# Feed-forward block: paced gathers of the down-projection rows, with one arrival semaphore per group of four blocks

A Trainium2 kernel in raw Bass, reviewed for correctness before it was run.

## The reference

~~~python
import numpy as np
import jax
import jax.numpy as jnp
def _softmax(x, axis=-1):
    return jax.nn.softmax(x, axis=axis)
def _gelu(x):
    return jax.nn.gelu(x, approximate=True)
def _silu(x):
    return jax.nn.silu(x)
def _sigmoid(x):
    return jax.nn.sigmoid(x)
def _layernorm(x, axis=-1, eps=1e-05):
    m = jnp.mean(x, axis=axis, keepdims=True)
    v = jnp.var(x, axis=axis, keepdims=True)
    return (x - m) / jnp.sqrt(v + eps)
def _scatter_add(tgt, idx, src, axis=0):
    return tgt.at[idx].add(src)
def _segment_sum(src, seg, n):
    return jax.ops.segment_sum(src, seg, n)
kernel_name = 'mk_prb_d1_jaxref_r4_9ba0bd'
def setup_inputs(seed: int=0):
    np.random.seed(seed)
    _w = jnp.asarray
    def _L0_attn_setup():
        import jax, jax.numpy as jnp
        import numpy as np
        B, T, HIDDEN = (2, 1024, 512)
        NUM_HEADS, HEAD_K, HEAD_V = (6, 64, 128)
        KEY_DIM, VALUE_DIM = (NUM_HEADS * HEAD_K, NUM_HEADS * HEAD_V)
        CONV_K, CHUNK, EPS = (4, 64, 1e-05)
        def short_conv(x, w):
            K = w.shape[1]
            xp = jnp.pad(x, ((0, 0), (K - 1, 0), (0, 0)))
            y = sum((xp[:, i:i + x.shape[1], :] * w[:, i] for i in range(K)))
            return jax.nn.silu(y)
        def l2norm(x):
            return x * jax.lax.rsqrt(jnp.sum(x * x, -1, keepdims=True))
        def _step(S, xs):
            qt, kt, vt, gt, bt = xs
            S = S * jnp.exp(gt)[..., None, None]
            pred = jnp.einsum('bhk,bhkv->bhv', kt, S)
            delta = (vt - pred) * bt[..., None]
            S = S + jnp.einsum('bhk,bhv->bhkv', kt, delta)
            return (S, jnp.einsum('bhk,bhkv->bhv', qt, S))
        def _chunk(S, xs):
            return jax.lax.scan(_step, S, xs)
        _chunk_ckpt = jax.checkpoint(_chunk)
        def gated_delta_rule(q, k, v, g, beta):
            b, t, h, dk = q.shape
            dv = v.shape[-1]
            q = l2norm(q) * dk ** (-0.5)
            k = l2norm(k)
            nc = t // CHUNK
            def to_scan(x):
                x = x.reshape(b, nc, CHUNK, *x.shape[2:])
                return jnp.moveaxis(x, 0, 2)
            xs = tuple(map(to_scan, (q, k, v, g, beta)))
            S0 = jnp.zeros((b, h, dk, dv), q.dtype)
            _, o = jax.lax.scan(_chunk_ckpt, S0, xs)
            return jnp.moveaxis(o, 2, 0).reshape(b, t, h, dv)
        key = jax.random.key(seed)
        ks = jax.random.split(key, 14)
        def lin(k, fi, fo):
            return jax.random.normal(k, (fi, fo), jnp.float32) / np.sqrt(fi)
        A = jax.random.uniform(ks[11], (NUM_HEADS,), minval=0.001, maxval=16.0)
        dt = jnp.exp(jax.random.uniform(ks[12], (NUM_HEADS,)) * (np.log(0.1) - np.log(0.001)) + np.log(0.001))
        dt = jnp.clip(dt, 0.0001)
        return {'hidden_states': jax.random.normal(ks[0], (B, T, HIDDEN), jnp.float32), 'Wq': lin(ks[1], HIDDEN, KEY_DIM), 'Wk': lin(ks[2], HIDDEN, KEY_DIM), 'Wv': lin(ks[3], HIDDEN, VALUE_DIM), 'Wa': lin(ks[4], HIDDEN, NUM_HEADS), 'Wb': lin(ks[5], HIDDEN, NUM_HEADS), 'Wg': lin(ks[6], HIDDEN, VALUE_DIM), 'Wo': lin(ks[7], VALUE_DIM, HIDDEN), 'conv_wq': jax.random.normal(ks[8], (KEY_DIM, CONV_K), jnp.float32) / np.sqrt(CONV_K), 'conv_wk': jax.random.normal(ks[9], (KEY_DIM, CONV_K), jnp.float32) / np.sqrt(CONV_K), 'conv_wv': jax.random.normal(ks[10], (VALUE_DIM, CONV_K), jnp.float32) / np.sqrt(CONV_K), 'A_log': jnp.log(A), 'dt_bias': dt + jnp.log(-jnp.expm1(-dt)), 'norm_weight': jnp.ones((HEAD_V,), jnp.float32)}
    _L0_attn_in = _L0_attn_setup()
    def _L0_ffn_setup():
        import jax, jax.numpy as jnp
        import numpy as np
        HIDDEN = 512
        INTER = 2048
        COMPRESSION = 128.9
        def _n_ctrl(out_size, in_size):
            return max(16, int(out_size * in_size / COMPRESSION))
        def _catmull_rom_grid(n_ctrl, n_samples):
            t = np.linspace(0.0, n_ctrl - 1.0, n_samples, dtype=np.float64)
            i = np.clip(np.floor(t).astype(np.int64), 0, n_ctrl - 2)
            f = (t - i).astype(np.float32)
            idx = np.stack([np.clip(i + k, 0, n_ctrl - 1) for k in (-1, 0, 1, 2)], axis=0)
            return (jnp.asarray(idx.astype(np.int32)), jnp.asarray(f))
        def spline_reconstruct(control_points, out_size, in_size):
            n = out_size * in_size
            idx, f = _catmull_rom_grid(control_points.shape[0], n)
            p0, p1, p2, p3 = (control_points[idx[0]], control_points[idx[1]], control_points[idx[2]], control_points[idx[3]])
            f2 = f * f
            f3 = f2 * f
            w = 0.5 * (2.0 * p1 + (p2 - p0) * f + (2.0 * p0 - 5.0 * p1 + 4.0 * p2 - p3) * f2 + (3.0 * p1 - p0 - 3.0 * p2 + p3) * f3)
            return w.reshape(out_size, in_size)
        key = jax.random.key(seed)
        k0, k1, k2, k3 = jax.random.split(key, 4)
        hidden_states = jax.random.normal(k0, (4, 512, HIDDEN), dtype=jnp.float32)
        gate_cp = jax.random.normal(k1, (_n_ctrl(INTER, HIDDEN),), dtype=jnp.float32) * 0.02
        up_cp = jax.random.normal(k2, (_n_ctrl(INTER, HIDDEN),), dtype=jnp.float32) * 0.02
        down_cp = jax.random.normal(k3, (_n_ctrl(HIDDEN, INTER),), dtype=jnp.float32) * 0.02
        return {'hidden_states': hidden_states, 'gate_cp': gate_cp, 'up_cp': up_cp, 'down_cp': down_cp}
    _L0_ffn_in = _L0_ffn_setup()
    _d = {'L0_attn_hidden_states': _L0_attn_in['hidden_states'], 'L0_attn_Wq': _L0_attn_in['Wq'], 'L0_attn_Wk': _L0_attn_in['Wk'], 'L0_attn_Wv': _L0_attn_in['Wv'], 'L0_attn_Wa': _L0_attn_in['Wa'], 'L0_attn_Wb': _L0_attn_in['Wb'], 'L0_attn_Wg': _L0_attn_in['Wg'], 'L0_attn_Wo': _L0_attn_in['Wo'], 'L0_attn_conv_wq': _L0_attn_in['conv_wq'], 'L0_attn_conv_wk': _L0_attn_in['conv_wk'], 'L0_attn_conv_wv': _L0_attn_in['conv_wv'], 'L0_attn_A_log': _L0_attn_in['A_log'], 'L0_attn_dt_bias': _L0_attn_in['dt_bias'], 'L0_attn_norm_weight': _L0_attn_in['norm_weight'], 'L0_ffn_gate_cp': _L0_ffn_in['gate_cp'], 'L0_ffn_up_cp': _L0_ffn_in['up_cp'], 'L0_ffn_down_cp': _L0_ffn_in['down_cp']}
    _x0 = _d['L0_attn_hidden_states']
    _d['L0_attn_hidden_states'] = jax.random.normal(jax.random.fold_in(jax.random.key(seed), 1), (1, 2048, 512), dtype=_x0.dtype)
    del _x0
    return _d
def reference(L0_attn_hidden_states, L0_attn_Wq, L0_attn_Wk, L0_attn_Wv, L0_attn_Wa, L0_attn_Wb, L0_attn_Wg, L0_attn_Wo, L0_attn_conv_wq, L0_attn_conv_wk, L0_attn_conv_wv, L0_attn_A_log, L0_attn_dt_bias, L0_attn_norm_weight, L0_ffn_gate_cp, L0_ffn_up_cp, L0_ffn_down_cp):
    def _L0_attn_ref(hidden_states, Wq, Wk, Wv, Wa, Wb, Wg, Wo, conv_wq, conv_wk, conv_wv, A_log, dt_bias, norm_weight):
        import jax, jax.numpy as jnp
        import numpy as np
        B, T, HIDDEN = (2, 1024, 512)
        NUM_HEADS, HEAD_K, HEAD_V = (6, 64, 128)
        KEY_DIM, VALUE_DIM = (NUM_HEADS * HEAD_K, NUM_HEADS * HEAD_V)
        CONV_K, CHUNK, EPS = (4, 64, 1e-05)
        def short_conv(x, w):
            K = w.shape[1]
            xp = jnp.pad(x, ((0, 0), (K - 1, 0), (0, 0)))
            y = sum((xp[:, i:i + x.shape[1], :] * w[:, i] for i in range(K)))
            return jax.nn.silu(y)
        def l2norm(x):
            return x * jax.lax.rsqrt(jnp.sum(x * x, -1, keepdims=True))
        def _step(S, xs):
            qt, kt, vt, gt, bt = xs
            S = S * jnp.exp(gt)[..., None, None]
            pred = jnp.einsum('bhk,bhkv->bhv', kt, S)
            delta = (vt - pred) * bt[..., None]
            S = S + jnp.einsum('bhk,bhv->bhkv', kt, delta)
            return (S, jnp.einsum('bhk,bhkv->bhv', qt, S))
        def _chunk(S, xs):
            return jax.lax.scan(_step, S, xs)
        _chunk_ckpt = jax.checkpoint(_chunk)
        def gated_delta_rule(q, k, v, g, beta):
            b, t, h, dk = q.shape
            dv = v.shape[-1]
            q = l2norm(q) * dk ** (-0.5)
            k = l2norm(k)
            nc = t // CHUNK
            def to_scan(x):
                x = x.reshape(b, nc, CHUNK, *x.shape[2:])
                return jnp.moveaxis(x, 0, 2)
            xs = tuple(map(to_scan, (q, k, v, g, beta)))
            S0 = jnp.zeros((b, h, dk, dv), q.dtype)
            _, o = jax.lax.scan(_chunk_ckpt, S0, xs)
            return jnp.moveaxis(o, 2, 0).reshape(b, t, h, dv)
        b, t, _ = hidden_states.shape
        q = short_conv(hidden_states @ Wq, conv_wq).reshape(b, t, NUM_HEADS, HEAD_K)
        k = short_conv(hidden_states @ Wk, conv_wk).reshape(b, t, NUM_HEADS, HEAD_K)
        v = short_conv(hidden_states @ Wv, conv_wv).reshape(b, t, NUM_HEADS, HEAD_V)
        beta = jax.nn.sigmoid(hidden_states @ Wb)
        g = -jnp.exp(A_log) * jax.nn.softplus(hidden_states @ Wa + dt_bias)
        o = gated_delta_rule(q, k, v, g, beta)
        gate = (hidden_states @ Wg).reshape(b, t, NUM_HEADS, HEAD_V)
        o = o * jax.lax.rsqrt(jnp.mean(o * o, -1, keepdims=True) + EPS) * norm_weight
        o = o * jax.nn.silu(gate)
        return o.reshape(b, t, VALUE_DIM) @ Wo
    def _L0_ffn_ref(hidden_states, gate_cp, up_cp, down_cp):
        import jax, jax.numpy as jnp
        import numpy as np
        HIDDEN = 512
        INTER = 2048
        COMPRESSION = 128.9
        def _n_ctrl(out_size, in_size):
            return max(16, int(out_size * in_size / COMPRESSION))
        def _catmull_rom_grid(n_ctrl, n_samples):
            t = np.linspace(0.0, n_ctrl - 1.0, n_samples, dtype=np.float64)
            i = np.clip(np.floor(t).astype(np.int64), 0, n_ctrl - 2)
            f = (t - i).astype(np.float32)
            idx = np.stack([np.clip(i + k, 0, n_ctrl - 1) for k in (-1, 0, 1, 2)], axis=0)
            return (jnp.asarray(idx.astype(np.int32)), jnp.asarray(f))
        def spline_reconstruct(control_points, out_size, in_size):
            n = out_size * in_size
            idx, f = _catmull_rom_grid(control_points.shape[0], n)
            p0, p1, p2, p3 = (control_points[idx[0]], control_points[idx[1]], control_points[idx[2]], control_points[idx[3]])
            f2 = f * f
            f3 = f2 * f
            w = 0.5 * (2.0 * p1 + (p2 - p0) * f + (2.0 * p0 - 5.0 * p1 + 4.0 * p2 - p3) * f2 + (3.0 * p1 - p0 - 3.0 * p2 + p3) * f3)
            return w.reshape(out_size, in_size)
        gate_w = spline_reconstruct(gate_cp, INTER, HIDDEN)
        up_w = spline_reconstruct(up_cp, INTER, HIDDEN)
        down_w = spline_reconstruct(down_cp, HIDDEN, INTER)
        gate = jnp.einsum('bsh,ih->bsi', hidden_states, gate_w)
        up = jnp.einsum('bsh,ih->bsi', hidden_states, up_w)
        inter = jax.nn.silu(gate) * up
        return jnp.einsum('bsi,hi->bsh', inter, down_w)
    x = L0_attn_hidden_states
    xn = _layernorm(x, axis=-1)
    x = x + _L0_attn_ref(xn, L0_attn_Wq, L0_attn_Wk, L0_attn_Wv, L0_attn_Wa, L0_attn_Wb, L0_attn_Wg, L0_attn_Wo, L0_attn_conv_wq, L0_attn_conv_wk, L0_attn_conv_wv, L0_attn_A_log, L0_attn_dt_bias, L0_attn_norm_weight) + _L0_ffn_ref(xn, L0_ffn_gate_cp, L0_ffn_up_cp, L0_ffn_down_cp)
    return x
_drawn_inputs = setup_inputs
def setup_inputs(seed=0):
    import zlib
    import numpy as np
    out = dict(_drawn_inputs(seed))
    spreads = {'L0_attn_norm_weight': (1.0, 0.2)}
    factors = {}
    for name, (base, spread) in spreads.items():
        noise = np.random.default_rng([zlib.crc32(name.encode()), seed]).standard_normal(out[name].shape)
        drawn = base * np.exp(spread * noise) if base else spread * noise
        out[name] = jnp.asarray(drawn.astype(out[name].dtype))
    for name, factor in factors.items():
        out[name] = (out[name] * factor).astype(out[name].dtype)
    return out
~~~

## The kernel before

This version passed the check below.

Parts that the change does not touch are left out, as marked.

~~~python
import concourse.bass as bass
from concourse import mybir
from contextlib import ExitStack
import numpy as np
F32 = mybir.dt.float32
F16 = mybir.dt.float16
BF16 = mybir.dt.bfloat16
U8 = mybir.dt.uint8
ALU = mybir.AluOpType
ACT = mybir.ActivationFunctionType
T_ALL, D = 2048, 512
HB = D // 128
ST = 512
NST = T_ALL // ST
CH = 128
NCH = ST // CH
NH, DK, DV = 6, 64, 128
NPAIR = NH // 2
KD, VD = NH * DK, NH * DV
TAPS = 4
NQK = 2 * KD // 128
NV = VD // 128
NBLK = NQK + NV
WCOLS = 2 * KD + 2 * VD
EPS = 1e-5
INTER = 2048
IB = INTER // 128
SUB = 32
NSUB = CH // SUB
W_SCALE = 64.0
NCP = max(16, int(INTER * D / 128.9))
NCOL = INTER * D // 128
NCR = NCOL // 128
MID = 64
NW = 8
NF = 8 + NW
NP = IB // 2
NG8 = IB // 8
ROW = HB * 3 * 2 * 4
HALF = NH // 2 * 128
NG = IB * HB
NSTG = 4
KQ_HEADS = ((0, 2), (1, 3), (4,), (5,))
# ... lines 44 to 147 left out
class Preparation:
# ... lines 149 to 175 left out
    def parts(self, i):
        P = self.P
# ... lines 178 to 210 left out
    SMALL = 16 * (2 + 2 * NPAIR + 3)
# ... lines 212 to 236 left out
    COEF_OUT = 16 * (1 + 4)
# ... lines 238 to 249 left out
    def decay_rates(self, act):
        P = self.P
# ... lines 252 to 330 left out
def attend(nc, A, scr, P, nst=NST):
    uses, per = bank_uses()
    with ExitStack() as ctx:
        def sb(name, shape, dt=F32):
            return ctx.enter_context(nc.sbuf_tensor(name, shape, dt))
        def sem(name):
            return ctx.enter_context(nc.semaphore(name))
        NCHH = NCH * NH
# ... lines 339 to 345 left out
        V = sb("V", [128, NCH, NH, DV])
        gate = sb("gate", [128, NCH, VD])
        ktok = sb("ktok", [128, NCH, KD])
        BA = sb("BA", [128, 2, NCHH, CH])
        eg = sb("eg", [128, 2, NH, CH])
        Xs = eg[:].rearrange("p a h c -> p (a h c)")[:, 0:2 * NH * SUB].rearrange("p (a h k) -> p a h k", a=2, h=NH)
        W = sb("W", [128, NCHH, CH])
# ... lines 353 to 379 left out
        O = rb[:, 2 * NH:4 * NH, :].rearrange("p (r h) d -> p r h d", r=2)
        sq = BA[:, 1, :, :].rearrange("p (n a) c -> p n (a c)", n=NQK)
        E = (eg[:, 0], vT[:, 1:3, :].rearrange("p a c -> p (a c)")[:, 0:NH * CH].rearrange("p (h c) -> p h c", h=NH))
        gm = (eg[:, 1], X2s[:].rearrange("p a h c -> p (a h c)").rearrange("p (h c) -> p h c", h=NH))
        tap_products = (eg[:].rearrange("p a h c -> p (a h c)").rearrange("p (t n) -> p t n", t=TAPS - 1), xb[:, 0:TAPS - 1, :])
        bank = [ctx.enter_context(nc.psum_tensor(f"bank{i}", [128, 512], F32)) for i in range(4)]
        wide = ctx.enter_context(nc.psum_tensor("bank4", [128, 1024], F32))
        bank += [wide[:, 512 * i:512 * i + 512] for i in range(2)]
        bank += [ctx.enter_context(nc.psum_tensor(f"bank{i}", [128, 512], F32)) for i in range(6, 8)]
# ... lines 389 to 409 left out
        ODD = (slice(SUB, 2 * SUB), slice(3 * SUB, 4 * SUB))
        EVEN = (slice(0, SUB), slice(2 * SUB, 3 * SUB))
        TOP, BOTTOM = slice(0, 64), slice(64, 128)
        LATE_BANK = uses[("X2", 0)][0]
        downs = Downs(nc, A, scr, sb, sem, eg, diag, vT, inv)
        SCRATCH = bank[0:2]
# ... lines 416 to 1267 left out
        def _(pool):
# ... lines 1269 to 1292 left out
                pool.wait_ge(taps_ready, s.val(TAPS * NV, TAPS * i + TAPS))
                g_.tensor_tensor(out=tp[:, 1, :], in0=tp[:, 1, :], in1=tp[:, 2, :], op=ALU.add).then_inc(tap_step, 1)
                pool.wait_ge(tap_step, s.val(2 * NV, 2 * i + 2))
                g_.tensor_tensor(out=c, in0=c, in1=tp[:, 1, :], op=ALU.add).then_inc(v_conv, 1)
            def square(s, n):
                pool.wait_ge(silu_done, s.val(NBLK, n + 1))
                src = kq[:, n % NPAIR, n // NPAIR, :]
                g_.tensor_tensor(out=square_of(n), in0=src, in1=src, op=ALU.mult).then_inc(sq_ready, 1)
            def masked_g(s, c):
                if c >= 2:
                    filled(pool, ("D", c - 2, 1), s)
                elif not s.first():
                    pool.wait_ge(downs.picked, NCH * s.idx())
                g_.tensor_tensor(out=gm[c % 2], in0=P.upto[:].unsqueeze(1).broadcast_to([128, NH, CH]),
                                 in1=g[:, c, :].unsqueeze(2).broadcast_to([128, NH, CH]), op=ALU.mult).then_inc(gm_ready, 1)
            def mask_weights(s, c):
                ready(pool, ("KQ", c, len(KQ_HEADS) - 1), s)
                a = BA[:, 1, NH * c:NH * c + NH, :]
                g_.tensor_tensor(out=a, in0=a, in1=P.upto[:].unsqueeze(1).broadcast_to([128, NH, CH]),
                                 op=ALU.mult).then_inc(a_masked, 1)
            def local(s):
                for n in range(NQK):
                    halo(s, n)
                    if n == 4:
                        pool.wait_ge(g_ready, s.val(1, 1))
                        masked_g(s, 0)
                    if n >= 2:
                        square(s, n - 2)
                masked_g(s, 1)
                square(s, NQK - 2)
                square(s, NQK - 1)
                for c in range(2, NCH):
                    masked_g(s, c)
                ready(pool, ("sums",), s)
                g_.tensor_tensor(out=nk[:], in0=sums[:, 3 * NCHH:4 * NCHH], in1=P.phalf[:, 0:NCHH],
                                 op=ALU.pow).then_inc(nk_ready, 1)
                for c in range(NCH - 1):
                    mask_weights(s, c)
                halo(s, NQK)
                for n in range(NQK, NBLK):
                    add_taps(s, n)
                    if s.first() and n == NBLK - 3:
                        pool.wait_ge(prep.coef_out, prep.COEF_OUT)
                        g_.memset(W[:], 0.0).then_inc(prep.cleared, 1)
                mask_weights(s, NCH - 1)
                if s.first():
                    pool.wait_ge(prep.cleared, 1)
                pool.wait_ge(a_masked, s.val(NCH, NCH))
                pool.wait_ge(t32_step, s.val(T32_STEPS, T32_STEPS))
                for n, q in enumerate((2, 3, 0, 1)):
                    rows = slice(SUB * q, SUB * q + SUB)
                    g_.tensor_copy(W[rows, :, rows], Wc[rows, 0:NCHH, :]).then_inc(w_placed, 1)
                    pool.wait_ge(w_placed, s.val(NSUB, n + 1))
            def beside(b, c):
                if c >= 1:
                    pool.wait_ge(og_ready, b.val(NCH, c))
                if c >= 1:
                    downs.low(pool, NCH * b.idx() + c - 1)
                if b.first():
                    samples.gather(pool, c)
                elif b.idx() < nst - 1:
                    samples.batch(pool, b.idx() - 1, c)
            s0 = At(None, 0)
            prep.constants(pool)
            g_.memset(diag[:], 0.0).then_inc(prep.diag_cleared, 1)
            ln_scale(s0)
            spill(s0)
            local(s0)
            for r in range(nst - 1):
                s, b = At(None, r + 1), At(None, r)
                beside(b, 0)
                ln_scale(s)
                norm_scale(b, 0)
                for c in range(1, NCH - 1):
                    beside(b, c)
                    norm_scale(b, c)
                spill(s)
                beside(b, NCH - 1)
                norm_scale(b, NCH - 1)
                pool.wait_ge(og_ready, b.val(NCH, NCH))
                downs.low(pool, NCH * b.idx() + NCH - 1)
                local(s)
            b = At(None, nst - 1)
            for c in range(NCH):
                beside(b, c)
                norm_scale(b, c)
            pool.wait_ge(og_ready, b.val(NCH, NCH))
            downs.low(pool, NCH * b.idx() + NCH - 1)
        @block.sync
        def _(sp):
            def load_x(s, b):
                if b is not None:
                    sp.wait_ge(v_conv, b.val(NV, NV))
                sp.dma_start(xb[:], x_v[s.idx()]).then_inc(x_in, 16)
            def load_residual(s, c):
                if not (s.first() and c < 2):
                    sp.wait_ge(y_out[c % 2], s.val(16 * NCH // 2, 16 * (c // 2)))
                sp.dma_start(xr[:, c % 2, :], xr_v[s.idx(), c]).then_inc(xr_in[c % 2], 16)
            def store_y(s, c):
                if c < NCH - 1:
                    ready(sp, ("WO", c), s)
                else:
                    sp.wait_ge(late_done, s.val(1, 1))
                sp.dma_start(y_v[s.idx(), c], xr[:, c % 2, :]).then_inc(y_out[c % 2], 16)
            s0 = At(None, 0)
            load_x(s0, None)
            prep.load_decay_weights(sp)
            prep.load_small(sp)
            prep.pad_control_points(sp)
            for i in range(NSTG, 2 * NSTG):
                prep.load_piece(sp, i)
            prep.gather_control_points(sp)
            load_residual(s0, 0)
            load_residual(s0, 1)
            prep.store_coefficients(sp)
            downs.load_powers(sp)
            samples.load_constants(sp)
            for r in range(nst - 1):
                s, b = At(None, r + 1), At(None, r)
                load_x(s, b)
                sp.wait_ge(t32_step, b.val(T32_STEPS, 3))
                for c in range(2):
                    downs.load(sp, NCH * b.idx() + c)
                if r >= 1:
                    sp.wait_ge(silu_done, b.val(NBLK, NBLK))
                    samples.load_rows(sp, r - 1)
                for c in range(NCH):
                    if r == 0:
                        samples.group(sp, c)
                    if c < 2:
                        downs.load(sp, NCH * b.idx() + 2 + c)
                for c in range(NCH - 2):
                    store_y(b, c)
                    load_residual(b, c + 2)
                downs.store(sp, b.idx())
                if r >= 1:
                    samples.keep(sp, r - 1)
                store_y(b, NCH - 2)
                load_residual(s, 0)
                store_y(b, NCH - 1)
                load_residual(s, 1)
            b = At(None, nst - 1)
            sp.wait_ge(v_conv, b.val(NV, NV))
            sp.wait_ge(t32_step, b.val(T32_STEPS, 3))
            for c in range(2):
                downs.load(sp, NCH * b.idx() + c)
            for c in range(2, NCH):
                downs.load(sp, NCH * b.idx() + c)
            for c in range(NCH - 2):
                store_y(b, c)
                load_residual(b, c + 2)
            downs.store(sp, b.idx())
            store_y(b, NCH - 2)
            store_y(b, NCH - 1)
            for i in range(2):
                sp.wait_ge(y_out[i], 16 * NCH // 2 * nst)
            sp.wait_ge(samples.kept, 32)
            sp.wait_ge(downs.down_stored, 32 * nst)
            sp.wait_ge(spilled, 32 * nst)
CONSTANTS = 14
DVE_STEPS = 3 * NQK + 5 + 2
LN_STEPS = NCH + 6
T32_STEPS = 5 + 2 * (SUB - 1) + 2 * (SUB // 2 - 1)
def feed(nc, A, scr, nst=NST):
    with ExitStack() as ctx:
        def sb(name, shape, dt=F32):
            return ctx.enter_context(nc.sbuf_tensor(name, shape, dt))
        def sem(name):
            return ctx.enter_context(nc.semaphore(name))
        pg = [ctx.enter_context(nc.psum_tensor(f"pg{i}", [128, 512], F32)) for i in range(2)]
        pu = [ctx.enter_context(nc.psum_tensor(f"pu{i}", [128, 512], F32)) for i in range(2)]
        pf = [ctx.enter_context(nc.psum_tensor(f"pf{i}", [128, 512], F32)) for i in range(2)]
        pd = [ctx.enter_context(nc.psum_tensor(f"pd{i}", [128, 512], F32)) for i in range(2)]
        b_hi = sb("b_hi", [128, NG8, HB, 128], F16)
        b_lo = sb("b_lo", [128, NG8, HB, 128], F16)
        c_hi = sb("c_hi", [128, 2, IB, 128], F16)
        c_lo = sb("c_lo", [128, 2, IB, 128], F16)
        dn = sb("dn", [128, IB, 2, D], F16)
        dw = sb("dw", [128, IB, 2, D], F16)
        x_hi = sb("fx_hi", [128, HB, ST], F16)
        x_lo = sb("fx_lo", [128, HB, ST], F16)
        f = sb("f", [128, 2, IB, ST], F16)
        MOVES = 4
        f_hi, f_lo = sb("f_hi", [128, MOVES, ST], F16), sb("f_lo", [128, MOVES, ST], F16)
        it = sb("it", [128, 2, IB, ST], F16)
        its = (it[:], dn[:].rearrange("p i a d -> p (i a d)").rearrange("p (a i c) -> p a i c", a=2, i=IB))
        cf = it[:].rearrange("p a i c -> p (a i c)").bitcast(F32)[:, 0:2 * NG * NF].rearrange("p (m c f) -> p m c f", m=2, f=NF)
        sg = sb("sg", [128, 2, ST])
        hh = sb("hh", [128, 2, ST])
        yr = sb("yr", [128, 2, D])
        member = sb("member", [128, IB], mybir.dt.uint32)
        ident = sb("fident", [128, 128])
        member_in = sem("member_in")
        basis_in = sem("basis_in")
        x_in, y_in, y_out = sem("fx_in"), [sem(f"y_in{i}") for i in range(2)], [sem(f"out{i}") for i in range(2)]
        down_in = sem("down_in")
        features_in, turned_made, ident_made = sem("features_in"), sem("turned_made"), sem("ident_made")
        turned_hi, turned_lo, hi_copied, lo_copied = sem("turned_hi"), sem("turned_lo"), sem("hi_copied"), sem("lo_copied")
        feat_made, feat_hi, feat_lo = sem("feat_made"), sem("feat_hi"), sem("feat_lo")
        moved = [sem(f"moved{n}") for n in range(MOVES)]
        gate_made, up_made, sg_ready, h_ready, hi_ready, it_ready = (
            sem("gate_made"), sem("up_made"), sem("sg_ready"), sem("h_ready"), sem("hi_ready"), sem("it_ready"))
        down_made, down_read = sem("down_made"), sem("down_read")
        block = ctx.enter_context(nc.Block())
        y_v = scr.y.rearrange("(s t p) d -> s t p d", t=NCH, p=128)
        o_v = A.out.rearrange("(n p) d -> n p d", p=128)
        TURNS = 2 * NP // 4
        LOW, HIGH = slice(0, 64), slice(64, 128)
        HALVES = ((LOW, HIGH), (HIGH, LOW))
        turn_banks = pd + [pg[1], pu[1]]
        def turned(part, n, e, half):
            return part[half, n % 2, 8 * (n // 2) + e:8 * (n // 2) + 8:2, :]
        def turned_from(n, e):
            return turn_banks[n][HALVES[e][0], :].rearrange("p (k r) -> p k r", r=128)
        @block.sync
        def _(sp):
            def load_x(s):
                if not s.first():
                    sp.wait_ge(feat_made, s.val(NP, 0))
                sp.dma_start(x_hi[:].rearrange("p b c -> p (b c)"), scr.xh[s.idx()]).then_inc(x_in, 16)
                sp.dma_start(x_lo[:].rearrange("p b c -> p (b c)"), scr.xl[s.idx()]).then_inc(x_in, 16)
            def move(s, n):
                g, b = n // HB, n % HB
                sp.wait_ge(feat_lo, s.val(NP, n + 1))
                for part, half in ((f_hi, 0), (f_lo, 64)):
                    sp.dma_start(f[half + NF * b:half + NF * (b + 1), s.idx() % 2, 8 * g:8 * g + 8, :],
                                 part[:, n % MOVES, :]).then_inc(moved[n % MOVES], 16)
            def store(s, t):
                sp.wait_ge(down_read, s.val(NCH, t + 1))
                sp.dma_start(o_v[s.val(NCH, t)], yr[:, t % 2, :]).then_inc(y_out[t % 2], 16)
            load_x(At(None, 0))
            for m in range(2):
                sp.dma_start(cf[:, m].rearrange("p c f -> p (c f)"), scr.cf[m]).then_inc(features_in, 16)
            for n in range(NP):
                move(At(None, 0), n)
            load_x(At(None, 1))
            for s in range(nst):
                for t in range(NCH):
                    if s < nst - 1:
                        move(At(None, s + 1), 2 * t)
                        move(At(None, s + 1), 2 * t + 1)
                    if s >= 1:
                        store(At(None, s - 1), t)
                if s < nst - 2:
                    load_x(At(None, s + 2))
            for t in range(NCH):
                store(At(None, nst - 1), t)
            for i in range(2):
                sp.wait_ge(y_out[i], 16 * NCH // 2 * nst)
        @block.gpsimd
        def _(pool):
            g_ = nc.gpsimd
            def load_y(s, t):
                if not (s.first() and t < 2):
                    pool.wait_ge(y_out[t % 2], s.val(16 * NCH // 2, 16 * (t // 2)))
                pool.dma_start(yr[:, t % 2, :], y_v[s.idx(), t]).then_inc(y_in[t % 2], 16)
            def gather(out, g, src, arrived):
                pool.indirect_dma_start(out, None, src, bass.IndirectOffsetOnAxis(ap=member[:, g:g + 1], axis=0)
                                        ).then_inc(arrived, 16)
            g_.memset(ident[:], 0.0).then_inc(ident_made, 1)
            pool.wait_ge(ident_made, 1)
            g_.affine_select(out=ident[:], in_=ident[:], compare_op=ALU.not_equal, fill=1.0, base=0,
                             pattern=[[-1, 128]], channel_multiplier=1).then_inc(ident_made, 1)
            pool.wait_ge(member_in, 16)
            for g in range(IB):
                gather(dw[:, g].rearrange("p a n -> p (a n)"), g, scr.down, down_in)
            for s in range(nst):
                for t in range(NCH):
                    load_y(At(None, s), t)
        @block.tensor
        def _(pe):
            def features(s, n):
                g, b, ps = n // HB, n % HB, pf[n % 2]
                if n == 0:
                    pe.wait_ge(x_in, s.val(32, 32))
                if s.first() and n == 0:
                    pe.wait_ge(basis_in, 32)
                if not (s.first() and n < 2):
                    pe.wait_ge(feat_lo, s.val(NP, n - 1))
                nc.tensor.matmul(ps[:], b_hi[:, g, b, :], x_hi[:, b, :], start=True, stop=False)
                nc.tensor.matmul(ps[:], b_hi[:, g, b, :], x_lo[:, b, :], start=False, stop=False)
                nc.tensor.matmul(ps[:], b_lo[:, g, b, :], x_hi[:, b, :], start=False, stop=True).then_inc(feat_made, 1)
            def turn_coefficients(n):
                m, k0 = n % 2, 4 * (n // 2)
                flat = cf[:, m].rearrange("p c f -> p (c f)")
                for k in range(4):
                    ins = nc.tensor.transpose(turn_banks[n][:, 128 * k:128 * k + 128],
                                              flat[:, 128 * (k0 + k):128 * (k0 + k + 1)], ident[:])
                ins.then_inc(turned_made, 1)
            def gate_up(s, i, m):
                ps, made, read = ((pg[i % 2], gate_made, sg_ready), (pu[i % 2], up_made, h_ready))[m]
                if not (s.first() and i < 2):
                    pe.wait_ge(read, s.val(IB, i - 1))
                if s.first() and i == 0 and m == 0:
                    pe.wait_ge(hi_copied, 2 * TURNS)
                    pe.wait_ge(lo_copied, 2 * TURNS)
                if m == 0 and i % 8 == 0:
                    for n in range(MOVES):
                        pe.wait_ge(moved[n], s.val(32 * NG8, 32 * (i // 8 + 1)))
                moving = f[:, s.idx() % 2, i, :]
                nc.tensor.matmul(ps[:], c_hi[:, m, i, :], moving, start=True, stop=False)
                nc.tensor.matmul(ps[:], c_lo[:, m, i, :], moving, start=False, stop=True).then_inc(made, 1)
            def down(s, t, j):
                if s.first() and t == 0 and j == 0:
                    pe.wait_ge(down_in, 16 * IB)
                if j == 0 and not (s.first() and t < 2):
                    pe.wait_ge(down_read, s.val(NCH, t - 1))
                if t == 0:
                    pe.wait_ge(it_ready, s.val(IB, 4 * j + 4))
                ps, tok, inner = pd[t % 2], slice(CH * t, CH * t + CH), its[s.idx() % 2]
                for i in range(4 * j, 4 * j + 4):
                    nc.tensor.matmul(ps[:], inner[:, 0, i, tok], dw[:, i, 0, :], start=i == 0, stop=False)
                    nc.tensor.matmul(ps[:], inner[:, 0, i, tok], dw[:, i, 1, :], start=False, stop=False)
                    ins = nc.tensor.matmul(ps[:], inner[:, 1, i, tok], dw[:, i, 0, :], start=False, stop=i == IB - 1)
                if j == 3:
                    ins.then_inc(down_made, 1)
            def groups(s, before, following):
                for i in range(IB):
                    gate_up(s, i, 0)
                    gate_up(s, i, 1)
                    if before is not None:
                        down(before, i // 4, i % 4)
                    if following is not None and i % 2 == 1:
                        features(following, i // 2)
            def neighbours(s):
                return At(None, s), At(None, s - 1) if s >= 1 else None, At(None, s + 1) if s < nst - 1 else None
            s0 = At(None, 0)
            for n in range(NP):
                features(s0, n)
                if n == 1:
                    pe.wait_ge(ident_made, 2)
                    pe.wait_ge(features_in, 32)
                if n % 2 == 1:
                    turn_coefficients(n // 2)
            for s in range(nst):
                groups(*neighbours(s))
            for t in range(NCH):
                for j in range(4):
                    down(At(None, nst - 1), t, j)
        @block.scalar
        def _(act):
            sc = nc.scalar
            act.dma_start(member[:], A.member).then_inc(member_in, 16)
            for functions, src in ((b_hi, A.basis_hi), (b_lo, A.basis_lo)):
                act.dma_start(functions[:].rearrange("p k b f -> p (k b f)"), src).then_inc(basis_in, 16)
            def feature_hi(s, n):
                act.wait_ge(feat_made, s.val(NP, n + 1))
                if not (s.first() and n < MOVES):
                    act.wait_ge(moved[n % MOVES], s.val(32 * NG8, 32 * (n // MOVES)))
                sc.activation(f_hi[:, n % MOVES, :], pf[n % 2][:], ACT.Copy, scale=1.0 / W_SCALE).then_inc(feat_hi, 1)
            def turned_high(n):
                act.wait_ge(turned_made, n + 1)
                for e, (own, other) in enumerate(HALVES):
                    sc.activation(turned(c_hi, n, e, own), turned_from(n, e), ACT.Copy, scale=W_SCALE).then_inc(turned_hi, 1)
                for e, (own, other) in enumerate(HALVES):
                    act.wait_ge(turned_hi, 2 * n + e + 1)
                    sc.activation(turned(c_hi, n, e, other), turned(c_hi, n, e, own), ACT.Copy).then_inc(hi_copied, 1)
            def gated(s, i):
                act.wait_ge(gate_made, s.val(IB, i + 1))
                if not (s.first() and i < 2):
                    act.wait_ge(h_ready, s.val(IB, i - 1))
                sc.activation(sg[:, i % 2, :], pg[i % 2][:], ACT.Silu, scale=1.0 / W_SCALE).then_inc(sg_ready, 1)
            def inter_hi(s, i):
                act.wait_ge(h_ready, s.val(IB, i + 1))
                sc.activation(its[s.idx() % 2][:, 0, i, :], hh[:, i % 2, :], ACT.Copy).then_inc(hi_ready, 1)
            def groups(s, following):
                for i in range(IB):
                    if following is not None and i >= 2 and i % 2 == 0:
                        feature_hi(following, i // 2 - 1)
                    gated(s, i)
                    if i >= 1:
                        inter_hi(s, i - 1)
                inter_hi(s, IB - 1)
                if following is not None:
                    feature_hi(following, NP - 1)
            s0 = At(None, 0)
            for n in range(NP):
                feature_hi(s0, n)
                if n % 2 == 1:
                    turned_high(n // 2)
            for s in range(nst):
                groups(At(None, s), At(None, s + 1) if s < nst - 1 else None)
        @block.vector
        def _(dve):
            v = nc.vector
            def feature_lo(s, n):
                dve.wait_ge(feat_hi, s.val(NP, n + 1))
                v.scalar_tensor_tensor(out=f_lo[:, n % MOVES, :], in0=pf[n % 2][:], scalar=1.0 / W_SCALE,
                                       in1=f_hi[:, n % MOVES, :], op0=ALU.mult, op1=ALU.subtract).then_inc(feat_lo, 1)
            def turned_low(n):
                for e, (own, other) in enumerate(HALVES):
                    dve.wait_ge(turned_hi, 2 * n + e + 1)
                    v.scalar_tensor_tensor(out=turned(c_lo, n, e, own), in0=turned_from(n, e), scalar=W_SCALE,
                                           in1=turned(c_hi, n, e, own), op0=ALU.mult, op1=ALU.subtract).then_inc(turned_lo, 1)
                for e, (own, other) in enumerate(HALVES):
                    dve.wait_ge(turned_lo, 2 * n + e + 1)
                    v.tensor_copy(turned(c_lo, n, e, other), turned(c_lo, n, e, own)).then_inc(lo_copied, 1)
            def product(s, i):
                dve.wait_ge(sg_ready, s.val(IB, i + 1))
                dve.wait_ge(up_made, s.val(IB, i + 1))
                if not (s.first() and i < 2):
                    dve.wait_ge(it_ready, s.val(IB, i - 1))
                v.tensor_tensor(hh[:, i % 2, :], sg[:, i % 2, :], pu[i % 2][:], ALU.mult).then_inc(h_ready, 1)
            def inter_lo(s, i):
                dve.wait_ge(hi_ready, s.val(IB, i + 1))
                inner = its[s.idx() % 2]
                v.tensor_tensor(inner[:, 1, i, :], hh[:, i % 2, :], inner[:, 0, i, :], ALU.subtract).then_inc(it_ready, 1)
            def finish(s, t):
                dve.wait_ge(down_made, s.val(NCH, t + 1))
                dve.wait_ge(y_in[t % 2], s.val(16 * NCH // 2, 16 * (t // 2 + 1)))
                v.scalar_tensor_tensor(out=yr[:, t % 2, :], in0=pd[t % 2][:], scalar=W_SCALE ** -2, in1=yr[:, t % 2, :],
                                       op0=ALU.mult, op1=ALU.add).then_inc(down_read, 1)
            def groups(s, before, following):
                for i in range(IB):
                    if before is not None and i >= 4 and i % 4 == 0:
                        finish(before, i // 4 - 1)
                    product(s, i)
                    if i >= 1:
                        inter_lo(s, i - 1)
                    if following is not None and i >= 2 and i % 2 == 0:
                        feature_lo(following, i // 2 - 1)
                inter_lo(s, IB - 1)
                if following is not None:
                    feature_lo(following, NP - 1)
                if before is not None:
                    finish(before, NCH - 1)
            s0 = At(None, 0)
            for n in range(NP):
                feature_lo(s0, n)
                if n % 2 == 1:
                    turned_low(n // 2)
            for s in range(nst):
                groups(At(None, s), At(None, s - 1) if s >= 1 else None, At(None, s + 1) if s < nst - 1 else None)
            for t in range(NCH):
                finish(At(None, nst - 1), t)
class Arrays:
    def __init__(self, aps, out, runs):
        self.x = aps["x"].rearrange("a t d -> (a t) d")
        self.out = out.rearrange("a t d -> (a t) d")
        self.Wq, self.Wk, self.Wv, self.Wg, self.Wo = (aps[n] for n in ("Wq", "Wk", "Wv", "Wg", "Wo"))
        self.Wa, self.Wb, self.A_log, self.dt_bias, self.nw = (aps[n] for n in ("Wa", "Wb", "A_log", "dt_bias", "nw"))
        self.cwq, self.cwk, self.cwv = (aps[n] for n in ("cwq", "cwk", "cwv"))
        self.gate_cp, self.up_cp, self.down_cp = (aps[n] for n in ("gate_cp", "up_cp", "down_cp"))
        self.frac, self.later, self.powers = (aps[n] for n in ("frac", "later", "powers"))
        self.basis_hi, self.basis_lo, self.offsets, self.picks, self.member = (
            aps[n] for n in ("basis_hi", "basis_lo", "offsets", "picks", "member"))
        self.runs = runs
class Scratch:
    def __init__(self, dram):
        self.pad, self.ctrl = dram("pad", [3, NCP + 3]), dram("ctrl_cols", [3, 5, NCOL])
        self.rows = dram("coef_rows", [INTER, ROW])
        self.grouped, self.cf = dram("coef_grouped", [128, IB, ROW]), dram("coef_features", [2, 128, NG * NF])
        self.coef = dram("coef_down", [2, 4, 2, NCOL], F16)
        self.down = dram("down_rows", [INTER, 2 * D], F16)
        self.y = dram("y_attn", [T_ALL, D])
        self.xh, self.xl = dram("xn_hi", [NST, 128, HB * ST], F16), dram("xn_lo", [NST, 128, HB * ST], F16)
class Samples:
    POINTS = 6
    STEPS = 2 + 2 * POINTS
    BATCHES = (4, 3, 3, 2)
    def __init__(self, nc, A, scr, sb, sem, raw, cv, inv):
        self.nc, self.A, self.scr = nc, A, scr
        self.member, self.piece = sb("member_of", [128, IB], mybir.dt.uint32), sb("piece", [128, NCH, ROW])
        self.picks = sb("picks", [128, NG * (NW + 4) // 4], mybir.dt.uint32)
        masks = self.picks[:].bitcast(U8)
        self.before = masks[:, 0:NG * NW].rearrange("p (c e) -> p c e", e=NW)
        self.past = masks[:, NG * NW:].rearrange("p (c k) -> p c k", k=4)
        self.rows = raw[:].rearrange("p a c -> p (a c)")[:, 0:IB * ROW]
        self.cubic = self.rows.rearrange("p (c m a k) -> p c m a k", m=3, a=2, k=4)
        self.early, self.offset = (cv[:, n, :].rearrange("p (c e) -> p c e", e=NW) for n in range(2))
        self.cf = inv[:, 0, :].rearrange("p (c f) -> p c f", f=NF)
        self.consts_in, self.rows_in, self.sampled, self.selected, self.kept = (
            sem(n) for n in ("consts_in", "rows_in", "sampled", "selected", "kept"))
        self.gathered = [sem(f"gathered{n}") for n in range(NCH)]
        self.grouped = [sem(f"grouped{n}") for n in range(NCH)]
        self.n = 0
    def load_constants(self, sp):
        sp.dma_start(self.member[:], self.A.member).then_inc(self.consts_in, 16)
        sp.dma_start(self.picks[:], self.A.picks).then_inc(self.consts_in, 16)
    def gather(self, pool, c):
        if c == 0:
            pool.wait_ge(self.consts_in, 32)
        for n in range(NCH):
            g = NCH * c + n
            if c >= 1:
                pool.wait_ge(self.grouped[n], 16 * c)
            pool.indirect_dma_start(self.piece[:, n, :], None, self.scr.rows,
                                    bass.IndirectOffsetOnAxis(ap=self.member[:, g:g + 1], axis=0)
                                    ).then_inc(self.gathered[n], 16)
    def group(self, sp, c):
        for n in range(NCH):
            sp.wait_ge(self.gathered[n], 16 * (c + 1))
            sp.dma_start(self.scr.grouped[:, NCH * c + n, :], self.piece[:, n, :]).then_inc(self.grouped[n], 16)
    def load_rows(self, sp, m):
        if m == 0:
            for n in range(NCH):
                sp.wait_ge(self.grouped[n], 16 * NCH)
        sp.dma_start(self.rows, self.scr.grouped.rearrange("p g n -> p (g n)")).then_inc(self.rows_in, 16)
        sp.dma_start(self.offset, self.A.offsets.rearrange("(c e) -> c e", e=NW).partition_broadcast(128)).then_inc(self.rows_in, 16)
    def keep(self, sp, m):
# ... lines 1793 to 1821 left out
class Downs:
# ... lines 1823 to 1875 left out
    def store(self, sp, b):
        sp.wait_ge(self.w_made, NCH * (b + 1))
        rows = self.scr.down.rearrange("(b p) (a n) -> p b a n", p=128, a=2)
        for a in range(2):
            sp.dma_start(rows[:, :, a, 128 * b:128 * b + 128], self.dn[:, :, a, :]).then_inc(self.down_stored, 16)
# ... lines 1881 to 1891 left out
def build(nc, A, nst=NST):
    def dram(name, shape, dt=F32):
        return nc.dram_tensor(name, shape, dt, kind="Internal").ap()
    scr = Scratch(dram)
    with ExitStack() as ctx:
        def sb(name, shape, dt=F32):
            return ctx.enter_context(nc.sbuf_tensor(name, shape, dt))
        P = Persistent(sb)
        attend(nc, A, scr, P, nst)
    feed(nc, A, scr, nst)
_INS = dict(x="L0_attn_hidden_states", Wq="L0_attn_Wq", Wk="L0_attn_Wk", Wv="L0_attn_Wv", Wa="L0_attn_Wa",
# ... lines 1903 to 1905 left out
def kernel(**inputs):
# ... lines 1907 to 1912 left out
    aps = {n: nc.dram_tensor(f"in_{n}", a.shape, mybir.dt.from_np(a.dtype), kind="ExternalInput").ap()
           for n, a in arrays.items()}
    out = nc.dram_tensor("out", [1, T_ALL, D], F32, kind="ExternalOutput").ap()
# ... lines 1916 to 1919 left out
~~~

## The change

The sixteen indirect gathers that fill `dw` no longer go out all at once. The GpSimd queue issues gather `g` only once gather `g - 2` has landed, so that about two are in flight and other DMAs of the start-up get their share of the engines. Arrival is counted on four semaphores, one for each group of four blocks. The first down projection can then start on a quarter of the weights instead of waiting for all sixteen gathers.

~~~diff
--- before.py
+++ after.py
@@ -1484,9 +1484,9 @@
         ident = sb("fident", [128, 128])
         member_in = sem("member_in")
         basis_in = sem("basis_in")
         x_in, y_in, y_out = sem("fx_in"), [sem(f"y_in{i}") for i in range(2)], [sem(f"out{i}") for i in range(2)]
-        down_in = sem("down_in")
+        down_in = [sem(f"down_in{j}") for j in range(IB // 4)]
         features_in, turned_made, ident_made = sem("features_in"), sem("turned_made"), sem("ident_made")
         turned_hi, turned_lo, hi_copied, lo_copied = sem("turned_hi"), sem("turned_lo"), sem("hi_copied"), sem("lo_copied")
         feat_made, feat_hi, feat_lo = sem("feat_made"), sem("feat_hi"), sem("feat_lo")
         moved = [sem(f"moved{n}") for n in range(MOVES)]
@@ -1554,9 +1554,11 @@
             g_.affine_select(out=ident[:], in_=ident[:], compare_op=ALU.not_equal, fill=1.0, base=0,
                              pattern=[[-1, 128]], channel_multiplier=1).then_inc(ident_made, 1)
             pool.wait_ge(member_in, 16)
             for g in range(IB):
-                gather(dw[:, g].rearrange("p a n -> p (a n)"), g, scr.down, down_in)
+                if g >= 2:
+                    pool.wait_ge(down_in[(g - 2) // 4], 16 * ((g - 2) % 4 + 1))
+                gather(dw[:, g].rearrange("p a n -> p (a n)"), g, scr.down, down_in[g // 4])
             for s in range(nst):
                 for t in range(NCH):
                     load_y(At(None, s), t)
         @block.tensor
@@ -1592,10 +1594,10 @@
                 moving = f[:, s.idx() % 2, i, :]
                 nc.tensor.matmul(ps[:], c_hi[:, m, i, :], moving, start=True, stop=False)
                 nc.tensor.matmul(ps[:], c_lo[:, m, i, :], moving, start=False, stop=True).then_inc(made, 1)
             def down(s, t, j):
-                if s.first() and t == 0 and j == 0:
-                    pe.wait_ge(down_in, 16 * IB)
+                if s.first() and t == 0:
+                    pe.wait_ge(down_in[j], 64)
                 if j == 0 and not (s.first() and t < 2):
                     pe.wait_ge(down_read, s.val(NCH, t - 1))
                 if t == 0:
                     pe.wait_ge(it_ready, s.val(IB, 4 * j + 4))
~~~

## The check

The check is the build for the chip, then a run in the instruction-level simulator with its race detector on. The run must end, and the outputs must be finite and agree with the reference within bounds. The ways it can end:

A. it passes
B. a data race: two accesses to the same memory (SBUF, PSUM or DRAM) that nothing orders, a PSUM bank conflict among them
C. a semaphore race: a wait that different increments can meet, or an increment or clear that is not ordered with a wait and can change what the wait sees
D. deadlock or hang: instructions wait on each other for ever, whether the build finds the cycle, the simulator stops, or the run times out
E. NaN or inf turns up in an output or on the way
F. wrong values: finite, but they differ from the reference by more than the check allows
G. a read of memory that was never written or still holds another tile's data, or an access out of bounds
H. the build refuses the kernel: no space, an operand or instruction that the hardware rules do not allow, or a check of the builder such as low-precision accumulation
I. the chip stops the program with an error

## The review, before the run

**What changed.** `down_in` becomes a list of `IB // 4 = 4` semaphores. Gather `g` increments `down_in[g // 4]` by 16. TensorE waits for 64 on `down_in[j]`, and GpSimd gains a wait before each gather from `g = 2` on.

**TensorE side.** `down(s, t, j)` reads `dw[:, i]` for `i` in `4*j .. 4*j+3`. Exactly those four gathers increment `down_in[j]`, to a total of 64. The wait `pe.wait_ge(down_in[j], 64)` therefore needs every increment the semaphore ever gets, so no subset can meet it. It runs at `s.first() and t == 0` for all four `j`. Later `t` and `s` follow in TensorE's program order. Safe.

**GpSimd side, worked out.** The line is `pool.wait_ge(down_in[(g - 2) // 4], 16 * ((g - 2) % 4 + 1))`.

- g=2 waits for `down_in[0] >= 16`. Gathers 0 and 1 have both been issued on `down_in[0]`, and nothing waited between them. Up to 32 may arrive.
- g=3 waits for 32 on the same semaphore, with gathers 0, 1 and 2 issued (48).
- g=4 waits for 48, with gathers 0 to 3 issued (64).
- g=5 waits for 64, the full total, and is unambiguous.
- g=6, 7 and 8 repeat the pattern on `down_in[1]`; g=10, 11 and 12 repeat it on `down_in[2]`.
- g=14 and 15 wait for 16 and 32 on `down_in[3]`, with two and then three gathers issued on it.

So the wait at g=2 is meant to mean that gather 0 has landed. Gather 1's increments can meet it instead, or a mixture such as 8 from each. The Trainium skill's page "DMA: Bandwidth & Descriptors" says that a DMA's sixteen engines finish independently. It also says that two DMAs in flight on one semaphore let an intermediate wait pass early, and that issue on the same queue does not order completions. Being on the one GpSimd queue does not settle which gather met the count.

The rest of the kernel avoids this shape. `Samples.gather` also issues from GpSimd and keeps `gathered[n]` and `grouped[n]` per slot. `moved`, `y_in` and `y_out` are per slot too, each reused only after a wait that covers its previous use. The new wait is the one visible place where a partial count is taken on a semaphore with several unordered DMAs outstanding.

**Does it corrupt data?** No. The wait is only a throttle, since each gather writes its own `dw[:, g]` and reads `scr.down`. Attention stored that earlier and waits for it with `sp.wait_ge(downs.down_stored, 32 * nst)`. Passing early only puts more gathers in flight. The fault is in the semaphore protocol, and a detector that checks waits would report it even though the numbers would be right.

**Deadlock.** Every wait at `g` asks for no more than gathers up to `g - 2` supply on that semaphore. `member_in` is met by the ScalarE queue's DMA. `load_y` comes after the gathers and is delayed, but no gather depends on it. No cycle.

**Other buffers.** `dw` has no other writer and is not aliased; the second inner buffer is carved from `dn`. `member` is read after `member_in >= 16`. The `yr`, `y_in` and `y_out` rotation is untouched. The PSUM banks `pd` keep their `down_read` wait, and the accumulation flags are unchanged.

**Build.** Three more semaphores take this block to about 36, below the 256 on the core, of which some are reserved. Shapes, dtypes and access patterns are the same. Numerics are identical.

**Least trusted place.** The pacing wait at `g = 2`, where 16 is asked of a semaphore on which two unordered gathers are outstanding. It passes only if the detector treats gathers on one queue as completing in order.

Chances: A 0.15, B 0.02, C 0.78, D 0.02, E 0.00, F 0.01, G 0.01, H 0.01, I 0.00.

Forecast: C

## The result

The version failed with a semaphore race.

~~~text
SemaphoreRace: Pool (I-9188) waits for semaphore $205 down_in0 >= 16, which can be met by Pool (I-9182) (incremented it to 16) and also by Pool (I-9185) (incremented it to 32): on hardware the wait may pass after either.
~~~

## The repair

A later version passed the same check. Against the failing version:

~~~diff
--- before.py
+++ after.py
@@ -1479,19 +1479,19 @@
         cf = it[:].rearrange("p a i c -> p (a i c)").bitcast(F32)[:, 0:2 * NG * NF].rearrange("p (m c f) -> p m c f", m=2, f=NF)
         sg = sb("sg", [128, 2, ST])
         hh = sb("hh", [128, 2, ST])
         yr = sb("yr", [128, 2, D])
         member = sb("member", [128, IB], mybir.dt.uint32)
         ident = sb("fident", [128, 128])
         member_in = sem("member_in")
         basis_in = sem("basis_in")
         x_in, y_in, y_out = sem("fx_in"), [sem(f"y_in{i}") for i in range(2)], [sem(f"out{i}") for i in range(2)]
-        down_in = [sem(f"down_in{j}") for j in range(IB // 4)]
+        down_in = [sem(f"down_in{j}") for j in range(2)]
         features_in, turned_made, ident_made = sem("features_in"), sem("turned_made"), sem("ident_made")
         turned_hi, turned_lo, hi_copied, lo_copied = sem("turned_hi"), sem("turned_lo"), sem("hi_copied"), sem("lo_copied")
         feat_made, feat_hi, feat_lo = sem("feat_made"), sem("feat_hi"), sem("feat_lo")
         moved = [sem(f"moved{n}") for n in range(MOVES)]
         gate_made, up_made, sg_ready, h_ready, hi_ready, it_ready = (
             sem("gate_made"), sem("up_made"), sem("sg_ready"), sem("h_ready"), sem("hi_ready"), sem("it_ready"))
         down_made, down_read = sem("down_made"), sem("down_read")
         block = ctx.enter_context(nc.Block())
         y_v = scr.y.rearrange("(s t p) d -> s t p d", t=NCH, p=128)
@@ -1550,20 +1550,20 @@
                 pool.indirect_dma_start(out, None, src, bass.IndirectOffsetOnAxis(ap=member[:, g:g + 1], axis=0)
                                         ).then_inc(arrived, 16)
             g_.memset(ident[:], 0.0).then_inc(ident_made, 1)
             pool.wait_ge(ident_made, 1)
             g_.affine_select(out=ident[:], in_=ident[:], compare_op=ALU.not_equal, fill=1.0, base=0,
                              pattern=[[-1, 128]], channel_multiplier=1).then_inc(ident_made, 1)
             pool.wait_ge(member_in, 16)
             for g in range(IB):
                 if g >= 2:
-                    pool.wait_ge(down_in[(g - 2) // 4], 16 * ((g - 2) % 4 + 1))
-                gather(dw[:, g].rearrange("p a n -> p (a n)"), g, scr.down, down_in[g // 4])
+                    pool.wait_ge(down_in[g % 2], 16 * (g // 2))
+                gather(dw[:, g].rearrange("p a n -> p (a n)"), g, scr.down, down_in[g % 2])
             for s in range(nst):
                 for t in range(NCH):
                     load_y(At(None, s), t)
         @block.tensor
         def _(pe):
             def features(s, n):
                 g, b, ps = n // HB, n % HB, pf[n % 2]
                 if n == 0:
                     pe.wait_ge(x_in, s.val(32, 32))
@@ -1590,19 +1590,20 @@
                     pe.wait_ge(lo_copied, 2 * TURNS)
                 if m == 0 and i % 8 == 0:
                     for n in range(MOVES):
                         pe.wait_ge(moved[n], s.val(32 * NG8, 32 * (i // 8 + 1)))
                 moving = f[:, s.idx() % 2, i, :]
                 nc.tensor.matmul(ps[:], c_hi[:, m, i, :], moving, start=True, stop=False)
                 nc.tensor.matmul(ps[:], c_lo[:, m, i, :], moving, start=False, stop=True).then_inc(made, 1)
             def down(s, t, j):
                 if s.first() and t == 0:
-                    pe.wait_ge(down_in[j], 64)
+                    for n in range(2):
+                        pe.wait_ge(down_in[n], 16 * (2 * j + 2))
                 if j == 0 and not (s.first() and t < 2):
                     pe.wait_ge(down_read, s.val(NCH, t - 1))
                 if t == 0:
                     pe.wait_ge(it_ready, s.val(IB, 4 * j + 4))
                 ps, tok, inner = pd[t % 2], slice(CH * t, CH * t + CH), its[s.idx() % 2]
                 for i in range(4 * j, 4 * j + 4):
                     nc.tensor.matmul(ps[:], inner[:, 0, i, tok], dw[:, i, 0, :], start=i == 0, stop=False)
                     nc.tensor.matmul(ps[:], inner[:, 0, i, tok], dw[:, i, 1, :], start=False, stop=False)
                     ins = nc.tensor.matmul(ps[:], inner[:, 1, i, tok], dw[:, i, 0, :], start=False, stop=i == IB - 1)
~~~

## Which parts matter

Each of these was run through the same check:

- only the part of the repair at lines 1488 to 1488 (from `down_in = [sem(f"down_in{j}") for j in range(IB // 4)]`) of the failing version: was refused by the build ("IndexError: list index out of range /   line 1918, in kernel: build(nc, Arrays(aps, out, runs)) /   line 1903, in build: feed(nc, A, scr, nst)")
- only the part of the repair at lines 1559 to 1560 (from `pool.wait_ge(down_in[(g - 2) // 4], 16 * ((g - 2) % 4 + 1))`) of the failing version: deadlocked ("DeadlockException: Deadlock detected! / simulate(): machine quiescent with 5 timeline(s) still parked — deadlock: /   core 0 I-10811: parked on SemWait { wait: SyncWait { sync_type: semaphore, id: 223, ant_name: Some("gate_made"), wait_mode: sem_ge_imm, wait_value: Some(20), wait_reg: None }, receive_overhead_ns: 4 }")
- only the part of the repair at lines 1599 to 1599 (from `pe.wait_ge(down_in[j], 64)`) of the failing version: failed with a semaphore race, as before
- the repair without its part at lines 1488 to 1488 (from `down_in = [sem(f"down_in{j}") for j in range(IB // 4)]`) of the failing version: passed the check
- the repair without its part at lines 1559 to 1560 (from `pool.wait_ge(down_in[(g - 2) // 4], 16 * ((g - 2) % 4 + 1))`) of the failing version: was refused by the build ("IndexError: list index out of range /   line 1919, in kernel: build(nc, Arrays(aps, out, runs)) /   line 1904, in build: feed(nc, A, scr, nst)")
- the repair without its part at lines 1599 to 1599 (from `pe.wait_ge(down_in[j], 64)`) of the failing version: was refused by the build ("IndexError: list index out of range /   line 1564, in feed: @block.tensor /   line 1630, in _: groups(*neighbours(s))")

## Why

**The fault.** The cause is the pairing of two lines in the GpSimd loop: `pool.wait_ge(down_in[(g - 2) // 4], 16 * ((g - 2) % 4 + 1))` and `gather(dw[:, g].rearrange("p a n -> p (a n)"), g, scr.down, down_in[g // 4])`. Neighbouring gathers share a semaphore, and the wait asks for a count below what has already been issued on it.

Trips g=0 and g=1 have no wait. Both gathers go out on `down_in[0]`, each adding 16. Trip g=2 then waits for `down_in[0] >= 16`, meaning "gather 0 has landed". Nothing orders the completions of gathers 0 and 1, so gather 1's increments, or a mixture from both, can meet that count.

This is the tool's message. Among the Pool waits on `down_in0`, only g=2 asks for 16. The two incrementers it names, one to 16 and one to 32, are the gathers of g=0 and g=1.

The same shape recurs. By arithmetic, g=3 asks for 32 with 48 issued and g=4 for 48 with 64 issued. Trips 6, 7, 8, 10, 11, 12, 14 and 15 repeat it on the other semaphores. Only g=5, 9 and 13 ask for a full total of 64. The message names only the first, so the later ones are counted here from the code and no run names them.

**The cure.** The repair at lines 1559 to 1560 alternates the gathers over `down_in[g % 2]` and waits for `16 * (g // 2)`. Before gather `g`, exactly `g // 2` gathers have been issued on that semaphore. The wait therefore asks for everything issued there, and at most one gather per semaphore is in flight. The count then means that gather `g - 2` has landed. That removes the race, and it makes the pacing true as well.

**The consequence on TensorE.** Line 1599 must follow the new numbering. Blocks 0 to `4*j+3` hold `2*j+2` gathers of each parity, so both semaphores must reach `16 * (2 * j + 2)`. Each of these counts is also unambiguous, because the next gather of a parity is issued only after the previous total is reached.

The runs of parts agree:

- Line 1599 alone leaves the race as before. The TensorE wait was not its source.
- Lines 1559 to 1560 alone deadlock. With the old `pe.wait_ge(down_in[j], 64)`, nothing increments `down_in[2]`. In TensorE's code order, `groups` for s=1 issues `gate_up` for i=0, 1, 2 and brings `gate_made` to 16 + 3 = 19. Then `down` with j=2 waits for `down_in[2]`. The `gate_up` of i=3, which would make 20, comes after it. ScalarE's wait for `gate_made` at 20 is the parked one in the message.
- Without line 1488 the repair passes. Shortening the list to two only drops unused semaphores. Line 1488 alone, or the repair without either other part, indexes past the two-entry list at build time.

The smallest repair is thus lines 1559 to 1560 together with line 1599.

**Not settled.** The message names one wait, and no run shows a failure of the outputs. TensorE asked for each semaphore's full 64 before reading `dw`, so by the code the values should have been right. That was not run apart from the checker.

## On a chip

On a chip the wait could pass before gather 0 had landed: the Trainium skill's page "DMA: Bandwidth & Descriptors" says that each DMA's sixteen engines finish independently and that two DMAs in flight on one semaphore can meet an intermediate count together. Here that would only loosen the pacing, because each gather writes its own `dw[:, g]` and TensorE waits for every increment its semaphore gets; this rests on the code, and no chip run is shown.

## The review in hindsight

The forecast was right, and so was the place. The deciding step was to set each wait's value beside what had been issued: "g=2 waits for `down_in[0] >= 16`. Gathers 0 and 1 have both been issued on `down_in[0]`, and nothing waited between them." That is the substance of the tool's message. The review did not let the shared GpSimd queue stand in for an order of completion. It also kept the protocol fault apart from data damage, which pointed to the semaphore race and away from wrong values or a data race.

One figure is off, without effect: "about 36" semaphores in this block. The printed `sem(...)` calls of `feed` come to 33 with the four `down_in`.

## What to carry to other kernels

When a throttle is added to a stream of DMAs, write beside each wait the total already issued on that semaphore. If the wait asks for less while more than one DMA may be in flight on that semaphore, and the later ones were issued without a wait that covers the earlier ones, different completions can meet it, and issue from one queue does not order them. To keep at most N in flight, rotate over N semaphores and, before reusing one, wait for everything issued on it so far. When the numbering of a semaphore changes, recount every consumer: here the new gather loop with the old TensorE wait deadlocked.
